# A change to a kernel

A Trainium2 kernel in Tile for eight cores. Each change is traced through the code before it is run; then its result is given, and at the end why.

## The inputs

From the reference program:

~~~python
kernel_name = 'mk_seq_postln_d1_jaxref_r8_995574'
_drawn_inputs = setup_float32
def setup_float32(seed: int=0):
    np.random.seed(seed)
    _w = jnp.asarray
    def _L0_attn_setup():
        import jax, jax.numpy as jnp
        import numpy as np
        B, S, DM = (2, 256, 256)
        H, KVH, HD = (16, 4, 128)
        REP = H // KVH
        ROPE_BASE = 10000.0
        EPS = 1e-06
        def _rope_tables(seq_len, dim):
            inv_freq = 1.0 / ROPE_BASE ** (jnp.arange(0, dim, 2, dtype=jnp.float32) / dim)
            t = jnp.arange(seq_len, dtype=jnp.float32)
            freqs = jnp.outer(t, inv_freq)
            emb = jnp.concatenate([freqs, freqs], -1)
            return (jnp.cos(emb), jnp.sin(emb))
        def _rotate_half(x):
            d = x.shape[-1] // 2
            return jnp.concatenate([-x[..., d:], x[..., :d]], axis=-1)
        key = jax.random.key(0)
        k0, k1, k2, k3, k4 = jax.random.split(key, 5)
        w = lambda k, o, i: jax.random.normal(k, (o, i), jnp.float32) * (1.0 / np.sqrt(i))
        return {'x': jax.random.normal(k0, (B, S, DM), jnp.float32), 'Wq': w(k1, H * HD, DM), 'Wk': w(k2, KVH * HD, DM), 'Wv': w(k3, KVH * HD, DM), 'Wo': w(k4, DM, H * HD)}
    _L0_attn_in = _L0_attn_setup()
    def _L0_ffn_setup():
        import jax, jax.numpy as jnp
        import numpy as np
        D_MODEL = 256
        HIDDEN = int(2 * D_MODEL * 4 / 3)
        def ternary_quant(w):
            s = jnp.mean(jnp.abs(w))
            q = jnp.clip(jnp.round(w / s), -1.0, 1.0) * s
            return w + jax.lax.stop_gradient(q - w)
        key = jax.random.key(0)
        k0, k1, k2, k3 = jax.random.split(key, 4)
        x = jax.random.normal(k0, (4, 512, D_MODEL), dtype=jnp.float32)
        std_in = 1.0 / np.sqrt(D_MODEL)
        std_h = 1.0 / np.sqrt(HIDDEN)
        w1 = jax.random.uniform(k1, (HIDDEN, D_MODEL), jnp.float32, -std_in, std_in)
        w3 = jax.random.uniform(k2, (HIDDEN, D_MODEL), jnp.float32, -std_in, std_in)
        w2 = jax.random.uniform(k3, (D_MODEL, HIDDEN), jnp.float32, -std_h, std_h)
        return {'x': x, 'w1': w1, 'w3': w3, 'w2': w2}
    _L0_ffn_in = _L0_ffn_setup()
    _d = {'L0_attn_x': _L0_attn_in['x'], 'L0_attn_Wq': _L0_attn_in['Wq'], 'L0_attn_Wk': _L0_attn_in['Wk'], 'L0_attn_Wv': _L0_attn_in['Wv'], 'L0_attn_Wo': _L0_attn_in['Wo'], 'L0_ffn_w1': _L0_ffn_in['w1'], 'L0_ffn_w3': _L0_ffn_in['w3'], 'L0_ffn_w2': _L0_ffn_in['w2']}
    _x0 = _d['L0_attn_x']
    _d['L0_attn_x'] = jax.random.normal(jax.random.fold_in(jax.random.key(0), 1), (1, 1024, 256), dtype=_x0.dtype)
    del _x0
    return _d
def setup_float32(seed=0):
    import zlib
    import numpy as np
    out = dict(_drawn_inputs(seed))
    spreads = {}
    factors = {}
    for name, (base, spread) in spreads.items():
        noise = np.random.default_rng([zlib.crc32(name.encode()), seed]).standard_normal(out[name].shape)
        drawn = base * np.exp(spread * noise) if base else spread * noise
        out[name] = jnp.asarray(drawn.astype(out[name].dtype))
    for name, factor in factors.items():
        out[name] = (out[name] * factor).astype(out[name].dtype)
    return out
def setup_inputs():
    return {k: jnp.asarray(v).astype(jnp.bfloat16) for k, v in setup_float32(0).items()}
~~~

## The kernel

This version passes the check below.

~~~python
from contextlib import ExitStack
import ml_dtypes
import numpy as np
from concourse import bass, mybir
from concourse.libnrt import PhysicalAddress, get_dma_mask_from_physical, logical_to_physical_core_id
BF = mybir.dt.bfloat16
F32 = mybir.dt.float32
AF = mybir.ActivationFunctionType
ALU = mybir.AluOpType
AX = mybir.AxisListType
G = [list(range(8))]
HEADS = ("core_a", "core_b")
HID = 682
WIN = 86
ENG = {'KtEa': 'ACT', 'Krawb': 'DVE', 'KtEb': 'ACT', 'mn0': 'DVE', 'mk0': 'ACT', 'ot0': 'ACT', 'oT0': 'DVE', 'mn1': 'DVE', 'ot1': 'ACT', 'oT1': 'DVE', 'yE1': 'DVE', 'ot2': 'ACT', 'oT2': 'DVE', 'yE2': 'DVE', 'mn3': 'DVE', 'mk3': 'ACT', 'ot3': 'ACT', 'oT3': 'DVE'}
ORDER = """
Kpb Kpa Krawb WvT Krawa Kuwb WvE Kyb Kuwa Vp Keb Kya Kminb VE WqT Wm Kfb Kea Wt WqA Kmina Ktb Kfa We WqD Kta KtEb Wab P1
KtEa St raw1 P2 EB Se Sr E1 uw1 raw2 P0 run uw2 Y1 raw0 tps Y2 e1 uw0 S1 P3 e2 mn1 tot f1 raw3 mn2 SC1 uw3 Y0 mk1 e0
half f2 mq1 n1 AV1 mn0 n0 Y3 f0 SC2 dr1 n2 e3 SC0 mk2 mk0 mn3 mq2 AV2 ot1 f3 mq0 dr2 SC3 T1 t2 mk3 AV0 oT1 ot2 t1 mq3
WO1 dr0 t0 ot0 T2 yE1 Ew AV3 oT2 E21 WO2 dr3 T0 ot3 yE2 oT0 E22 WO0 T3 yE0 oT3 E20 WO3 yE3 E23
"""
def input_shard_spec():
    return {
        "L0_attn_x": (None, "hbm", None),
        "L0_attn_Wq": (HEADS, None),
        "L0_attn_Wk": (HEADS, None),
        "L0_attn_Wv": (HEADS, None),
        "L0_attn_Wo": (None, HEADS),
    }
def _tables():
    bf = ml_dtypes.bfloat16
    inv = 1.0 / 10000.0 ** (np.arange(0, 128, 2, dtype=np.float32) / 128.0)
    ang = np.arange(1024, dtype=np.float32)[None, :] * np.concatenate([inv, inv])[:, None].astype(np.float32)
    cs = np.stack([np.cos(ang), np.sin(ang)], 1)
    cs = cs.reshape(128, 2, 2, 512).transpose(2, 0, 1, 3)
    ident = np.eye(128, dtype=np.float32)
    rotT = np.zeros((128, 128), np.float32)
    for f in range(64):
        rotT[f + 64, f] = -1.0
        rotT[f, f + 64] = 1.0
    mask = np.triu(np.ones((128, 128), np.float32))
    perm = np.zeros((128, 128), np.float32)
    for t in range(128):
        perm[t, (t % 4) * 32 + t // 4] = 1.0
    consts = np.concatenate([ident, rotT, mask, perm], 1)
    tab = np.zeros((128, 8), np.float32)
    tab[:, 0:8] = 1.0
    tab[0:6, 7] = 0.0
    tab[WIN:, :] = 0.0
    return np.ascontiguousarray(cs).astype(bf), consts.astype(bf), tab
def _route(arm, rank):
    base = arm.logical - arm.logical % 8
    src, dst = (logical_to_physical_core_id(base + r, arm.node_id_4, trn_type="TRN2") for r in (arm.logical % 8, rank))
    to = PhysicalAddress.from_phys(dst)
    return to.rid, to.pnc, get_dma_mask_from_physical(src, dst)
def _split_engines(masks, each):
    got, taken = {}, 0
    for i in sorted(range(len(masks)), key=lambda i: masks[i].bit_count()):
        free = [e for e in range(16) if (masks[i] & ~taken) >> e & 1][:each]
        assert len(free) == each
        got[i] = sum(1 << e for e in free)
        taken |= got[i]
    return [got[i] for i in range(len(masks))]
def kernel(tc, ins, outs):
    nc = tc.nc
    x, Wq, Wk, Wv, Wo = (ins["L0_attn_" + n] for n in ("x", "Wq", "Wk", "Wv", "Wo"))
    w1, w3, w2 = (ins["L0_ffn_" + n] for n in ("w1", "w3", "w2"))
    out = outs[0]
    cs_np, consts_np, tab_np = _tables()
    cs_d = nc.inline_tensor(cs_np, "rope_cs")
    consts_d = nc.inline_tensor(consts_np, "mat_consts")
    tab_d = nc.inline_tensor(tab_np, "core_tab")
    with ExitStack() as st:
        pool = st.enter_context(tc.sbuf_pool(name="sbuf", bufs=1))
        wk = st.enter_context(tc.sbuf_pool(name="work", bufs=2))
        pp = st.enter_context(tc.psum_pool(name="ps", bufs=2))
        p1 = st.enter_context(tc.psum_pool(name="ps1", bufs=1))
        st.enter_context(tc.manual_schedule())
        xT = pool.tile([128, 2, 512], BF, name="xT")
        wkT = pool.tile([128, 2, 128], BF, name="wkT")
        wvT = pool.tile([128, 2, 128], BF, name="wvT")
        wqT = pool.tile([128, 2, 512], BF, name="wqT")
        woT = pool.tile([128, 4, 256], BF, name="woT")
        cs = pool.tile([128, 2, 512], BF, name="cs")
        con = pool.tile([128, 256], BF, name="con")
        con2 = pool.tile([128, 256], BF, name="con2")
        tab = pool.tile([128, 8], F32, name="tab")
        xres = pool.tile([128, 256], BF, name="xres")
        w13n = pool.tile([96, 2, 256], BF, name="w13n")
        w2n = pool.tile([32, 8, 96], BF, name="w2n")
        wvn = pool.tile([128, 256], BF, name="wvn")
        wqn = pool.tile([128, 4, 256], BF, name="wqn")
        zt = pool.tile([128, 512], BF, name="zt")
        v = pool.tile([128, 4, 130], BF, name="v")
        S = pool.tile([128, 4, 130], BF, name="S")
        smine = pool.tile([128, 130], BF, name="smine")
        emine = pool.tile([128, 3], F32, name="emine")
        eps5 = pool.tile([128, 1], F32, name="eps5")
        ones = pool.tile([128, 128], F32, name="ones")
        ysend = pool.tile([128, 4, 256], BF, name="ysend")
        act0 = pool.tile([128, 1], BF, name="act0")
        nc.sync.dma_start_transpose(out=xT[:], in_=x[0])
        nc.sync.dma_start_transpose(out=wkT[:], in_=Wk[:, :])
        nc.sync.dma_start_transpose(out=woT[:], in_=Wo[:, :])
        nc.scalar.dma_start(out=con[:], in_=consts_d[:, 0:256])
        nc.scalar.dma_start(out=tab[:], in_=tab_d[:, :])
        nc.scalar.dma_start(out=wvn[:], in_=Wv[:, :])
        nc.scalar.dma_start(out=wqn[:], in_=Wq.rearrange("(h p) d -> p h d", p=128))
        nc.scalar.dma_start(out=con2[:], in_=consts_d[:, 256:512])
        nc.vector.memset(zt[:], 0.0)
        nc.vector.memset(w13n[64:96, :, :], 0.0)
        nc.vector.memset(w2n[:], 0.0)
        nc.vector.memset(v[:, :, 128:130], 1.0)
        nc.vector.memset(smine[:], 0.0)
        nc.vector.memset(eps5[:], 1e-5)
        pid_g = nc.gpsimd.partition_id()
        nc.gpsimd.dma_start(out=cs[:], in_=cs_d[bass.ds(pid_g % 2, 1)].rearrange("o p a t -> p (o a) t"))
        last = HID - WIN
        w_start = nc.s_assert_within(pid_g * WIN - (pid_g // 7) * (7 * WIN - last), 0, last,
                                     skip_runtime_bounds_check_because="86 pid - 6 [pid = 7] lies in 0..596")
        nc.gpsimd.dma_start(out=w13n[0:WIN, 0, :], in_=w1[bass.ds(w_start, WIN), :])
        nc.gpsimd.dma_start(out=w13n[0:WIN, 1, :], in_=w3[bass.ds(w_start, WIN), :])
        w2r = w2[bass.ds(pid_g * 32, 32), :]
        nc.gpsimd.dma_start(out=w2n[:, 0:7, 0:WIN], in_=w2r[:, 0:7 * WIN].rearrange("p (r i) -> p r i", r=7))
        nc.gpsimd.dma_start(out=w2n[:, 7, 6:WIN], in_=w2r[:, 7 * WIN:HID])
        nc.gpsimd.memset(ones[:], 1.0)
        nc.gpsimd.memset(S[:, 0, :], 0.0)
        nc.scalar.activation(out=act0[:], in_=v[:, 0, 128:129], func=AF.Ln)
        pid_v = nc.vector.partition_id()
        pid_s = nc.sync.partition_id()
        nc.sync.dma_start(out=xres[:], in_=x[0].rearrange("(p i) f -> p i f", i=4)[:, bass.ds(pid_s // 2, 1), :].rearrange("p o f -> p (o f)"))
        ident, rotT, mask, perm = con[:, 0:128], con[:, 128:256], con2[:, 0:128], con2[:, 128:256]
        eall = pool.tile([128, 8, 3], F32, name="eall")
        w13all = pool.tile([128, 768, 2, 2], BF, name="w13all")
        w2all = pool.tile([128, 8, 192], BF, name="w2all")
        yall = pool.tile([128, 4, 256], BF, name="yall")
        every = pool.tile([128, 8, 256], BF, name="every")
        kf = pool.tile([128, 512], BF, name="kf")
        kt = pool.tile([128, 4, 128], BF, name="kt")
        qf = pool.tile([128, 4, 4, 128], BF, name="qf")
        wT = pool.tile([128, 576], BF, name="wT")
        run = pool.tile([128, 3, 129], F32, name="run")
        tot = pool.tile([128, 3], F32, name="tot")
        half = pool.tile([128, 3], F32, name="half")
        nhalf = pool.tile([128, 3], F32, name="nhalf")
        fin = pool.tile([128, 1], F32, name="fin")
        neg = pool.tile([128, 576], BF, name="neg")
        qw13 = pool.tile([128, 96, 2, 2], BF, name="qw13")
        qw2 = pool.tile([128, 192], BF, name="qw2")
        ps_x = p1.tile([128, 512], F32, name="ps_x")
        w_ps, den_ps = ps_x[:, 0:256], ps_x[:, 256:272].rearrange("p (c h) -> p c h", c=4)
        ps_m = p1.tile([128, 2, 4, 128], BF, name="ps_m")
        turn = [0]
        def m_half():
            turn[0] ^= 1
            return ps_m[:, turn[0], :, :]
        def warm(n, lhsT, rhs):
            for _ in range(n):
                d = pp.tile([128, 512], F32, name="ps_blk")
                nc.tensor.matmul(d[:], lhsT=lhsT, rhs=rhs, start=True, stop=True)
        warm(6, zt[:, 0:128], zt[:])
        def evac(on, out, in_):
            if on == "ACT":
                nc.scalar.activation(out=out, in_=in_, func=AF.Copy)
            else:
                nc.vector.tensor_copy(out=out, in_=in_)
        T, ops = {}, {}
        def op(f):
            ops[f.__name__.rstrip('_')] = f
            return f
        def rope_ops(sfx, src, dst, cs_ap, n, names, heads):
            n_raw, n_uw, n_y, n_e, n_min, n_f = names
            def raw():
                T["raw" + sfx] = r = wk.tile([128, n], BF, name=f"raw{n}")
                evac(ENG.get(n_raw, "ACT"), r[:], src())
            def uw():
                T["uw" + sfx] = t = wk.tile([128, 2, n], BF, name=f"uw{n}")
                r = T["raw" + sfx][:]
                o, i = t[:], r.unsqueeze(1).to_broadcast([128, 2, n])
                if heads:
                    o = t[:].rearrange("p a (h t) -> p a h t", h=4)
                    i = r.rearrange("p (h t) -> p h t", h=4).unsqueeze(1).to_broadcast([128, 2, 4, 128])
                nc.vector.tensor_tensor(out=o, in0=i, in1=cs_ap, op=ALU.mult)
            def y():
                T["y" + sfx] = t = pp.tile([128, 512], F32, name="ps_y")
                nc.tensor.matmul(t[:, 0:n], lhsT=ident, rhs=T["uw" + sfx][:, 0, :], start=True, stop=False)
                nc.tensor.matmul(t[:, 0:n], lhsT=rotT, rhs=T["uw" + sfx][:, 1, :], start=False, stop=True)
            def e():
                T["e" + sfx] = t = wk.tile([128, n], BF, name=f"e{n}")
                nc.scalar.activation(out=t[:], in_=T["y" + sfx][:, 0:n], func=AF.Exp)
            def mn():
                t = T["e" + sfx]
                if ENG.get(n_min, "DVE" if n < 512 else "POOL") == "DVE":
                    nc.vector.tensor_scalar(out=t[:], in0=t[:], scalar1=1.0, scalar2=None, op0=ALU.min)
                else:
                    nc.gpsimd.tensor_scalar(out=t[:], in0=t[:], scalar1=1.0, scalar2=None, op0=ALU.min)
            def f():
                nc.vector.scalar_tensor_tensor(out=dst, in0=T["y" + sfx][:, 0:n], scalar=1.0, in1=T["e" + sfx][:], op0=ALU.add, op1=ALU.max)
            for name, fn in zip(names, (raw, uw, y, e, mn, f)):
                ops[name] = fn
        for i, sfx in enumerate("ab"):
            sl = slice(i * 256, (i + 1) * 256)
            def kp(sfx=sfx, sl=sl):
                T["kps" + sfx] = t = pp.tile([128, 512], F32, name="ps_blk")
                for k in range(2):
                    nc.tensor.matmul(t[:, 0:256], lhsT=wkT[:, k, :], rhs=xT[:, k, sl], start=k == 0, stop=k == 1)
            def ktr(sfx=sfx, i=i):
                T["ktp" + sfx] = t = m_half()
                for c in range(2):
                    o = (2 * i + c) * 128
                    nc.tensor.transpose(t[:, c, :], kf[:, o:o + 128], ident)
            def kte(sfx=sfx, i=i):
                evac(ENG.get("KtE" + sfx, "DVE"), kt[:, 2 * i:2 * i + 2, :], T["ktp" + sfx][:, 0:2, :])
            ops["Kp" + sfx], ops["Kt" + sfx], ops["KtE" + sfx] = kp, ktr, kte
            rope_ops("k" + sfx, lambda sfx=sfx: T["kps" + sfx][:, 0:256], kf[:, sl], cs[:, :, sl], 256,
                     [n + sfx for n in ("Kraw", "Kuw", "Ky", "Ke", "Kmin", "Kf")], False)
        @op
        def WqT():
            T["wqp"] = t = pp.tile([128, 2, 512], BF, name="ps_blk")
            for k in range(2):
                for h in range(4):
                    nc.tensor.transpose(t[:, k, h * 128:(h + 1) * 128], wqn[:, h, k * 128:(k + 1) * 128], ident)
        @op
        def WqA():
            evac("ACT", wqT[:, 0, :], T["wqp"][:, 0, :])
        @op
        def WqD():
            evac("DVE", wqT[:, 1, :], T["wqp"][:, 1, :])
        @op
        def WvT():
            T["wvp"] = t = m_half()
            for k in range(2):
                nc.tensor.transpose(t[:, k, :], wvn[:, k * 128:(k + 1) * 128], ident)
        @op
        def WvE():
            evac(ENG.get("WvE", "DVE"), wvT[:], T["wvp"][:, 0:2, :])
        @op
        def Vp():
            T["vps"] = t = pp.tile([128, 4, 128], F32, name="ps_blk")
            for c in range(4):
                for k in range(2):
                    nc.tensor.matmul(t[:, c, :], lhsT=xT[:, k, c * 128:(c + 1) * 128], rhs=wvT[:, k, :], start=k == 0, stop=k == 1)
        @op
        def VE():
            evac("ACT", v[:, :, 0:128], T["vps"][:])
        @op
        def Wm():
            nc.vector.tensor_scalar(out=w13n[:], in0=w13n[:], scalar1=tab[0:96, bass.ds(pid_v, 1)], scalar2=None, op0=ALU.mult)
        @op
        def Wt():
            T["wps"] = t = pp.tile([128, 1024], BF, name="ps_blk")
            for i in range(2):
                for k in range(2):
                    o = (i * 2 + k) * 96
                    nc.tensor.transpose(t[:, o:o + 96], w13n[:, i, k * 128:(k + 1) * 128], ident[0:96, 0:96])
            for j in range(6):
                nc.tensor.transpose(t[:, 384 + j * 32:416 + j * 32], w2n[:].rearrange("p r i -> p (r i)")[:, j * 128:(j + 1) * 128], ident[0:32, 0:32])
        @op
        def We():
            evac("ACT", wT[:], T["wps"][:, 0:576])
        @op
        def Wab():
            nc.vector.tensor_reduce(out=emine[:], in_=wT[:].rearrange("p (a b) -> p a b", a=3), op=ALU.add,
                                    axis=AX.X, apply_absolute_value=True)
        @op
        def St():
            T["stt"] = t = pp.tile([128, 512], F32, name="ps_av")
            for c in range(4):
                nc.tensor.matmul(t[:, 0:129], lhsT=kt[:, c, :], rhs=v[:, c, 0:129], start=c == 0, stop=c == 3)
        @op
        def Se():
            nc.vector.tensor_copy(out=smine[:, 0:129], in_=T["stt"][:, 0:129])
        @op
        def Sr():
            T["str"] = t = pp.tile([128, 512], F32, name="ps_av")
            for n in (1, 2, 3):
                for c in range(n):
                    nc.tensor.matmul(t[:, (n - 1) * 129:n * 129], lhsT=kt[:, c, :], rhs=v[:, c, 0:129], start=c == 0, stop=c == n - 1)
        @op
        def run_():
            evac("ACT", run[:], T["str"][:, 0:387].rearrange("p (a b) -> p a b", a=3))
        cc = st.enter_context(tc.collective(replica_groups=G, shared_outs=[S[:, 0, :], eall[:], w13all[:], w2all[:], yall[:], every[:]], sems=7))
        sem_s, sem_e, sem_w, sem_w2, sem_y, sem_o, sem_o2 = cc.sems
        @op
        def E1():
            for arm in tc.SwitchCoreId([mybir.EngineType.Pool], n=256):
                me = arm.logical % 8
                rid, pnc, mask_ = _route(arm, me ^ 1)
                if me % 2 == 0:
                    cc.remote_dma(S[:, 0, :], smine[:], remote_sem=sem_s, pid=pnc, routing_id=rid, dma_engine_mask=mask_)
                else:
                    cc.wait_inc(sem_s, mask_.bit_count(), acquire=[S[:, 0, :]])
        @op
        def EB():
            inc = cc.remote_dma_broadcast_einops(eall[:], emine[:], remote_sem=sem_e, repeat="R p f -> S p R f")
            cc.wait_inc(sem_e, inc, acquire=[eall[:]])
        @op
        def S1():
            e = nc.gpsimd if ENG.get("S1", "POOL") == "POOL" else nc.vector
            e.tensor_tensor(out=S[:, 1:4, 0:129], in0=run[:], in1=S[:, 0:1, 0:129].to_broadcast([128, 3, 129]), op=ALU.add)
        @op
        def tps():
            T["tps"] = t = w_ps
            nc.tensor.matmul(t[:, 0:24], lhsT=ones[:], rhs=eall[:], start=True, stop=True)
        @op
        def tot_():
            nc.vector.tensor_reduce(out=tot[:], in_=T["tps"][:, 0:24].rearrange("p (r a) -> p a r", a=3), op=ALU.add, axis=AX.X)
        @op
        def half_():
            nc.gpsimd.tensor_scalar(out=half[:], in0=tot[:], scalar1=0.5 / (HID * 256), scalar2=None, op0=ALU.mult)
            nc.gpsimd.tensor_scalar(out=nhalf[:], in0=tot[:], scalar1=-0.5 / (HID * 256), scalar2=None, op0=ALU.mult)
        for i in range(3):
            sl = slice(i * 192, (i + 1) * 192)
            def less(i=i, sl=sl):
                (nc.vector if ENG.get(f"n{i}", "POOL") == "DVE" else nc.gpsimd).tensor_scalar(out=neg[:, sl], in0=wT[:, sl], scalar1=nhalf[:, i:i + 1], scalar2=None, op0=ALU.is_lt)
            def tern(i=i, sl=sl):
                o, a, b = qw2[:], wT[:, sl], neg[:, sl]
                if i < 2:
                    o = qw13[:, :, i, :].rearrange("p n k -> p k n")
                    a, b = (t.rearrange("p (k n) -> p k n", k=2) for t in (a, b))
                nc.vector.scalar_tensor_tensor(out=o, in0=a, scalar=half[:, i:i + 1], in1=b, op0=ALU.is_gt, op1=ALU.subtract)
            ops[f"n{i}"], ops[f"t{i}"] = less, tern
        @op
        def Ew():
            w13r = w13all[:].rearrange("p (r n) i k -> p r (n i k)", r=8)
            inc = cc.remote_dma_broadcast_einops(w13r, qw13[:].rearrange("p n i k -> p (n i k)"), remote_sem=sem_w, repeat="R p f -> S p R f")
            cc.wait_inc(sem_w, inc, acquire=[w13r])
            inc = cc.remote_dma_broadcast_einops(w2all[:], qw2[:], remote_sem=sem_w2, repeat="R p f -> S p R f")
            cc.wait_inc(sem_w2, inc, acquire=[w2all[:]])
            nc.gpsimd.tensor_tensor(out=fin[:], in0=half[:, 0:1], in1=half[:, 1:2], op=ALU.mult)
            nc.gpsimd.tensor_tensor(out=fin[:], in0=fin[:], in1=half[:, 2:3], op=ALU.mult)
            nc.gpsimd.tensor_scalar(out=fin[:], in0=fin[:], scalar1=4.0, scalar2=None, op0=ALU.mult)
        def chunk_ops(c):
            sl = slice(c * 128, (c + 1) * 128)
            def P():
                T["P", c] = t = pp.tile([128, 4, 128], F32, name="ps_blk")
                for h in range(4):
                    for k in range(2):
                        nc.tensor.matmul(t[:, h, :], lhsT=wqT[:, k, h * 128:(h + 1) * 128], rhs=xT[:, k, sl], start=k == 0, stop=k == 1)
            rope_ops(f"q{c}", lambda: T["P", c][:].rearrange("p h t -> p (h t)"), qf[:, c, :, :].rearrange("p h t -> p (h t)"),
                     cs[:, :, sl].unsqueeze(2).to_broadcast([128, 2, 4, 128]), 512,
                     [f"{n}{c}" for n in ("raw", "uw", "Y", "e", "mn", "f")], True)
            def SC():
                T["SC", c] = t = pp.tile([128, 4, 128], F32, name="ps_blk")
                nc.tensor.matmul(t[:], lhsT=kf[:, sl], rhs=qf[:, c, :, :], start=True, stop=True)
            def mk():
                T["A", c] = t = wk.tile([128, 4, 128], BF, name="A")
                if ENG.get(f"mk{c}", "DVE") == "DVE":
                    nc.vector.tensor_tensor(out=t[:], in0=T["SC", c][:], in1=mask.unsqueeze(1).to_broadcast([128, 4, 128]), op=ALU.mult)
                else:
                    T["A0", c] = a = wk.tile([128, 4, 128], BF, name="A0")
                    evac("ACT", a[:], T["SC", c][:])
            def mq():
                if ENG.get(f"mk{c}", "DVE") != "DVE":
                    nc.gpsimd.tensor_tensor(out=T["A", c][:], in0=T["A0", c][:], in1=mask.unsqueeze(1).to_broadcast([128, 4, 128]), op=ALU.mult)
            def AV():
                T["av", c] = t = pp.tile([128, 4, 128], F32, name="ps_av")
                A = T["A", c]
                for h in range(4):
                    nc.tensor.matmul(t[:, h, :], lhsT=qf[:, c, h, :], rhs=S[:, c, 0:128], start=True, stop=False)
                    nc.tensor.matmul(t[:, h, :], lhsT=A[:, h, :], rhs=v[:, c, 0:128], start=False, stop=True)
                for h in range(4):
                    nc.tensor.matmul(den_ps[:, c, h:h + 1], lhsT=qf[:, c, h, :], rhs=S[:, c, 128:129], start=True, stop=False)
                    nc.tensor.matmul(den_ps[:, c, h:h + 1], lhsT=A[:, h, :], rhs=v[:, c, 128:129], start=False, stop=True)
            def dr():
                den = wk.tile([128, 4], F32, name="den")
                nc.vector.tensor_scalar(out=den[:], in0=den_ps[:, c, :], scalar1=1e-6, scalar2=None, op0=ALU.add)
                T["rec", c] = t = wk.tile([128, 4], F32, name="rec")
                nc.vector.reciprocal(out=t[:], in_=den[:])
            def ot():
                T["ot", c] = t = wk.tile([128, 4, 128], BF, name="o_tok")
                if ENG.get(f"ot{c}", "ACT") == "DVE":
                    nc.vector.tensor_tensor(out=t[:], in0=T["av", c][:], in1=T["rec", c][:].unsqueeze(2).to_broadcast([128, 4, 128]), op=ALU.mult)
                else:
                    for h in range(4):
                        nc.scalar.activation(out=t[:, h, :], in_=T["av", c][:, h, :], func=AF.Copy, scale=T["rec", c][:, h:h + 1])
            def TT():
                T["otp", c] = t = m_half()
                for h in range(4):
                    nc.tensor.transpose(t[:, h, :], T["ot", c][:, h, :], perm)
            def oT():
                T["oT", c] = t = wk.tile([128, 4, 128], BF, name="oT")
                evac(ENG.get(f"oT{c}", "ACT"), t[:], T["otp", c])
            def WO():
                T["yp", c] = t = w_ps
                for h in range(4):
                    nc.tensor.matmul(t, lhsT=T["oT", c][:, h, :], rhs=woT[:, h, :], start=h == 0, stop=h == 3)
            def yE():
                evac(ENG.get(f"yE{c}", "ACT"), ysend[:, c, :], T["yp", c])
            def E2():
                for arm in tc.SwitchCoreId([mybir.EngineType.Pool], n=256):
                    me = arm.logical % 8
                    to = [_route(arm, 2 * i + me % 2) for i in range(4)]
                    cc.remote_dma_fused([
                        bass.RemoteDMATransfer(
                            dma_engine_mask=engines,
                            srcs=[ysend[i * 32:(i + 1) * 32, c, :]],
                            dsts=[bass.Dst(yall[c * 32:(c + 1) * 32, me // 2, :], rid=rid, pnc=pnc, write_sem=sem_y.sem)],
                            alu_op=bass.HOSTGEN_ALU_COPY)
                        for i, ((rid, pnc, _), engines) in enumerate(zip(to, _split_engines([m for _, _, m in to], 4)))])
            for f, n in ((P, "P"), (SC, "SC"), (mk, "mk"), (mq, "mq"), (AV, "AV"), (dr, "dr"), (ot, "ot"), (TT, "T"), (oT, "oT"), (WO, "WO"), (yE, "yE"), (E2, "E2")):
                ops[f"{n}{c}"] = f
        for c in range(4):
            chunk_ops(c)
        order = ORDER.split()
        assert sorted(order) == sorted(ops), set(ops) ^ set(order)
        for name in order:
            ops[name]()
        cc.wait_inc(sem_y, 4 * 4 * 4, acquire=[yall[:]])
        oT = T["oT", int(order[-1][-1])]
        warm(4, ident, oT[:].rearrange("p h t -> p (h t)"))
        def ln_stats(src):
            st6 = wk.tile([128, 6], F32, name="st6")
            nc.vector.bn_stats(out=st6[:], in_=src)
            mv = wk.tile([128, 2], F32, name="mv")
            nc.vector.bn_aggr(out=mv[:], in_=st6[:])
            lv = wk.tile([128, 1], F32, name="lv")
            nc.scalar.activation(out=lv[:], in_=mv[:, 1:2], func=AF.Ln, bias=eps5[:])
            rs = wk.tile([128, 1], F32, name="rs")
            nc.scalar.activation(out=rs[:], in_=lv[:], func=AF.Exp, scale=-0.5)
            return mv[:, 0:1], rs[:]
        zp = pp.tile([128, 256], F32, name="ps_y")
        nc.tensor.matmul(zp[:], lhsT=ident, rhs=xres[:], start=True, stop=False)
        for r in range(4):
            nc.tensor.matmul(zp[:], lhsT=ident, rhs=yall[:, r, :], start=False, stop=r == 3)
        mean, rs = ln_stats(zp[:])
        nc.scalar.activation(out=act0[:], in_=rs, func=AF.Tanh)
        warm(3, ident, oT[:].rearrange("p h t -> p (h t)"))
        x1b = pool.tile([128, 256], BF, name="x1b")
        nc.vector.tensor_scalar(out=x1b[:], in0=zp[:], scalar1=mean, scalar2=rs, op0=ALU.subtract, op1=ALU.mult)
        xtp = m_half()[:, 0:2, :]
        for k in range(2):
            nc.tensor.transpose(xtp[:, k, :], x1b[:, k * 128:(k + 1) * 128], ident)
        x1T = pool.tile([128, 2, 128], BF, name="x1T")
        nc.vector.tensor_copy(out=x1T[:], in_=xtp)
        x1 = pool.tile([128, 256], F32, name="x1")
        nc.vector.tensor_scalar(out=x1[:], in0=zp[:], scalar1=mean, scalar2=rs, op0=ALU.subtract, op1=ALU.mult)
        x1l = pool.tile([128, 256], BF, name="x1l")
        nc.vector.tensor_tensor(out=x1l[:], in0=x1[:], in1=x1b[:], op=ALU.subtract)
        hps = {}
        for b in range(2):
            for i in (1, 0):
                hps[i, b] = hp = pp.tile([128, 3, 128], F32, name="ps_blk" if b == 0 else "ps_y")
                for j in range(3):
                    jj = b * 3 + j
                    for k in range(2):
                        nc.tensor.matmul(hp[:, j, :], lhsT=w13all[:, jj * 128:(jj + 1) * 128, i, k], rhs=x1T[:, k, :], start=k == 0, stop=k == 1)
        fp = pp.tile([128, 512], F32, name="ps_av")[:, 0:256]
        nc.tensor.matmul(fp, lhsT=ident, rhs=x1b[:], start=True, stop=False)
        nc.tensor.matmul(fp, lhsT=ident, rhs=x1l[:], start=False, stop=False)
        p = pool.tile([128, 6, 128], BF, name="p")
        pt = pool.tile([128, 6, 128], BF, name="pt")
        w2r = lambda j: w2all[:, :, j * 32:(j + 1) * 32]
        ths = []
        for b in range(2):
            h3s = wk.tile([128, 3, 128], BF, name="h3s")
            nc.scalar.activation(out=h3s[:], in_=hps[1, b][:], func=AF.Copy, scale=fin[:])
            th = wk.tile([128, 3, 128], BF, name="th")
            nc.scalar.activation(out=th[:], in_=hps[0, b][:], func=AF.Tanh, scale=half[:, 0:1])
            bs = slice(b * 3, b * 3 + 3)
            nc.vector.tensor_tensor(out=p[:, bs, :], in0=hps[0, b][:], in1=h3s[:], op=ALU.mult)
            nc.vector.tensor_tensor(out=pt[:, bs, :], in0=p[:, bs, :], in1=th[:], op=ALU.mult)
            ths.append(th)
            for q in (p, pt):
                for j in range(b * 3, b * 3 + 3):
                    nc.tensor.matmul(fp, lhsT=q[:, j, :], rhs=w2r(j), start=False, stop=q is pt and j == 5)
        nc.scalar.activation(out=act0[:], in_=ones[:, 0:1], func=AF.Ln)
        mean, rs = ln_stats(fp)
        xo = pool.tile([128, 256], BF, name="xo")
        nc.vector.tensor_scalar(out=xo[:], in0=fp, scalar1=mean, scalar2=rs, op0=ALU.subtract, op1=ALU.mult)
        for i, sem in enumerate((sem_o, sem_o2)):
            sl = slice(i * 64, (i + 1) * 64)
            inc = cc.remote_dma_broadcast_einops(every[sl], xo[sl, :], remote_sem=sem, repeat="R p f -> S p R f")
            cc.wait_inc(sem, inc, acquire=[every[sl]])
            for g, eng in enumerate((nc.sync, nc.scalar)):
                eng.dma_start(out=out[0].rearrange("(g p i) f -> g p i f", g=2, i=4)[g, sl],
                              in_=every[sl].rearrange("p (i g) f -> p g i f", g=2)[:, g])
~~~

## The check

Each version is built for the chip and then run in the instruction-level simulator with its race detector on. The run must end, and the outputs must be finite and agree with the reference within bounds. A version can fail by a data race, a semaphore race, a deadlock, NaN or inf, wrong values, a read of memory that it has not written, or a refusal by the build. The simulator fills memory that was never written with NaN and refuses most reads of bytes that still belong to an earlier tile. Tile gives a tile its slot at its first write; tiles of one tag take their slots in the order in which the code first writes them, while other ready work may be reordered; a deadlock over slots is found when the kernel is built.

## Change 1, to the kernel above

~~~diff
--- before.py
+++ after.py
@@ -9,19 +9,19 @@
 ALU = mybir.AluOpType
 AX = mybir.AxisListType
 G = [list(range(8))]
-HEADS = ("core_a", "core_b")
+HEADS = ("core_b", "hbm")
 HID = 682
 WIN = 86
-ENG = {'KtEa': 'ACT', 'Krawb': 'DVE', 'KtEb': 'ACT', 'mn0': 'DVE', 'mk0': 'ACT', 'ot0': 'ACT', 'oT0': 'DVE', 'mn1': 'DVE', 'ot1': 'ACT', 'oT1': 'DVE', 'yE1': 'DVE', 'ot2': 'ACT', 'oT2': 'DVE', 'yE2': 'DVE', 'mn3': 'DVE', 'mk3': 'ACT', 'ot3': 'ACT', 'oT3': 'DVE'}
+ENG = {'Krawa': 'DVE', 'KtEa': 'ACT', 'WvE': 'ACT', 'n0': 'DVE', 'mn0': 'DVE', 'ot0': 'ACT', 'yE0': 'DVE', 'ot2': 'ACT', 'ot3': 'ACT'}
 ORDER = """
-Kpb Kpa Krawb WvT Krawa Kuwb WvE Kyb Kuwa Vp Keb Kya Kminb VE WqT Wm Kfb Kea Wt WqA Kmina Ktb Kfa We WqD Kta KtEb Wab P1
-KtEa St raw1 P2 EB Se Sr E1 uw1 raw2 P0 run uw2 Y1 raw0 tps Y2 e1 uw0 S1 P3 e2 mn1 tot f1 raw3 mn2 SC1 uw3 Y0 mk1 e0
-half f2 mq1 n1 AV1 mn0 n0 Y3 f0 SC2 dr1 n2 e3 SC0 mk2 mk0 mn3 mq2 AV2 ot1 f3 mq0 dr2 SC3 T1 t2 mk3 AV0 oT1 ot2 t1 mq3
-WO1 dr0 t0 ot0 T2 yE1 Ew AV3 oT2 E21 WO2 dr3 T0 ot3 yE2 oT0 E22 WO0 T3 yE0 oT3 E20 WO3 yE3 E23
+WqT Kpb WqA WvT Krawb WqD WvE Kpa Kuwb P0 Krawa Wm Kyb raw0 Kuwa P3 Keb Kya uw0 raw3 Vp Kea Kminb P1 uw3 VE Kmina raw1
+Kfb P2 Kfa Ktb uw1 Y0 raw2 Y3 KtEb e0 uw2 Wt e3 mn0 Kta f0 KtEa mn3 We St Y2 Se Wab SC0 e2 Sr E1 f3 EB run mn2 mk0 SC3
+Y1 mq0 mk3 AV0 e1 S1 mq3 f2 tps mn1 dr0 SC2 tot AV3 ot0 mk2 mq2 dr3 half T0 f1 ot3 n2 AV2 n0 n1 t0 SC1 oT0 dr2 T3 mk1
+oT3 WO0 mq1 t1 ot2 AV1 yE0 t2 E20 WO3 dr1 Ew T2 ot1 yE3 oT2 E23 T1 WO2 oT1 yE2 WO1 E22 yE1 E21
 """
 def input_shard_spec():
     return {
-        "L0_attn_x": (None, "hbm", None),
+        "L0_attn_x": (None, "core_a", None),
         "L0_attn_Wq": (HEADS, None),
         "L0_attn_Wk": (HEADS, None),
         "L0_attn_Wv": (HEADS, None),
@@ -95,26 +95,25 @@
         S = pool.tile([128, 4, 130], BF, name="S")
         smine = pool.tile([128, 130], BF, name="smine")
         emine = pool.tile([128, 3], F32, name="emine")
-        eps5 = pool.tile([128, 1], F32, name="eps5")
         ones = pool.tile([128, 128], F32, name="ones")
+        mhalf = pool.tile([128, 1], F32, name="mhalf")
         ysend = pool.tile([128, 4, 256], BF, name="ysend")
         act0 = pool.tile([128, 1], BF, name="act0")
         nc.sync.dma_start_transpose(out=xT[:], in_=x[0])
         nc.sync.dma_start_transpose(out=wkT[:], in_=Wk[:, :])
         nc.sync.dma_start_transpose(out=woT[:], in_=Wo[:, :])
         nc.scalar.dma_start(out=con[:], in_=consts_d[:, 0:256])
+        nc.scalar.dma_start(out=wqn[:], in_=Wq.rearrange("(h p) d -> p h d", p=128))
+        nc.scalar.dma_start(out=wvn[:], in_=Wv[:, :])
         nc.scalar.dma_start(out=tab[:], in_=tab_d[:, :])
-        nc.scalar.dma_start(out=wvn[:], in_=Wv[:, :])
-        nc.scalar.dma_start(out=wqn[:], in_=Wq.rearrange("(h p) d -> p h d", p=128))
         nc.scalar.dma_start(out=con2[:], in_=consts_d[:, 256:512])
         nc.vector.memset(zt[:], 0.0)
         nc.vector.memset(w13n[64:96, :, :], 0.0)
         nc.vector.memset(w2n[:], 0.0)
         nc.vector.memset(v[:, :, 128:130], 1.0)
         nc.vector.memset(smine[:], 0.0)
-        nc.vector.memset(eps5[:], 1e-5)
         pid_g = nc.gpsimd.partition_id()
-        nc.gpsimd.dma_start(out=cs[:], in_=cs_d[bass.ds(pid_g % 2, 1)].rearrange("o p a t -> p (o a) t"))
+        nc.gpsimd.dma_start(out=cs[:], in_=cs_d[bass.ds(pid_g // 4, 1)].rearrange("o p a t -> p (o a) t"))
         last = HID - WIN
         w_start = nc.s_assert_within(pid_g * WIN - (pid_g // 7) * (7 * WIN - last), 0, last,
                                      skip_runtime_bounds_check_because="86 pid - 6 [pid = 7] lies in 0..596")
@@ -123,12 +122,13 @@
         w2r = w2[bass.ds(pid_g * 32, 32), :]
         nc.gpsimd.dma_start(out=w2n[:, 0:7, 0:WIN], in_=w2r[:, 0:7 * WIN].rearrange("p (r i) -> p r i", r=7))
         nc.gpsimd.dma_start(out=w2n[:, 7, 6:WIN], in_=w2r[:, 7 * WIN:HID])
+        nc.gpsimd.memset(mhalf[:], -0.5)
         nc.gpsimd.memset(ones[:], 1.0)
         nc.gpsimd.memset(S[:, 0, :], 0.0)
-        nc.scalar.activation(out=act0[:], in_=v[:, 0, 128:129], func=AF.Ln)
+        nc.scalar.activation(out=act0[:], in_=v[:, 0, 128:129], func=AF.Exp)
         pid_v = nc.vector.partition_id()
         pid_s = nc.sync.partition_id()
-        nc.sync.dma_start(out=xres[:], in_=x[0].rearrange("(p i) f -> p i f", i=4)[:, bass.ds(pid_s // 2, 1), :].rearrange("p o f -> p (o f)"))
+        nc.sync.dma_start(out=xres[:], in_=x[0].rearrange("(p i) f -> p i f", i=4)[:, bass.ds(pid_s % 4, 1), :].rearrange("p o f -> p (o f)"))
         ident, rotT, mask, perm = con[:, 0:128], con[:, 128:256], con2[:, 0:128], con2[:, 128:256]
         eall = pool.tile([128, 8, 3], F32, name="eall")
         w13all = pool.tile([128, 768, 2, 2], BF, name="w13all")
@@ -279,14 +279,14 @@
         @op
         def run_():
             evac("ACT", run[:], T["str"][:, 0:387].rearrange("p (a b) -> p a b", a=3))
-        cc = st.enter_context(tc.collective(replica_groups=G, shared_outs=[S[:, 0, :], eall[:], w13all[:], w2all[:], yall[:], every[:]], sems=7))
-        sem_s, sem_e, sem_w, sem_w2, sem_y, sem_o, sem_o2 = cc.sems
+        cc = st.enter_context(tc.collective(replica_groups=G, shared_outs=[S[:, 0, :], eall[:], w13all[:], w2all[:], yall[:], every[:]], sems=11))
+        sem_s, sem_e, sem_w, sem_w2, sem_y, sem_o, sem_o2, *sem_l = cc.sems
         @op
         def E1():
             for arm in tc.SwitchCoreId([mybir.EngineType.Pool], n=256):
                 me = arm.logical % 8
-                rid, pnc, mask_ = _route(arm, me ^ 1)
-                if me % 2 == 0:
+                rid, pnc, mask_ = _route(arm, me ^ 4)
+                if me < 4:
                     cc.remote_dma(S[:, 0, :], smine[:], remote_sem=sem_s, pid=pnc, routing_id=rid, dma_engine_mask=mask_)
                 else:
                     cc.wait_inc(sem_s, mask_.bit_count(), acquire=[S[:, 0, :]])
@@ -390,14 +390,15 @@
             def E2():
                 for arm in tc.SwitchCoreId([mybir.EngineType.Pool], n=256):
                     me = arm.logical % 8
-                    to = [_route(arm, 2 * i + me % 2) for i in range(4)]
+                    to = [_route(arm, me - me % 4 + i) for i in range(4)]
                     cc.remote_dma_fused([
                         bass.RemoteDMATransfer(
                             dma_engine_mask=engines,
                             srcs=[ysend[i * 32:(i + 1) * 32, c, :]],
-                            dsts=[bass.Dst(yall[c * 32:(c + 1) * 32, me // 2, :], rid=rid, pnc=pnc, write_sem=sem_y.sem)],
+                            dsts=[bass.Dst(yall[c * 32:(c + 1) * 32, me % 4, :], rid=rid, pnc=pnc, write_sem=sem_y.sem)],
                             alu_op=bass.HOSTGEN_ALU_COPY)
-                        for i, ((rid, pnc, _), engines) in enumerate(zip(to, _split_engines([m for _, _, m in to], 4)))])
+                        for i, ((rid, pnc, _), engines) in enumerate(zip(to, _split_engines([m for _, _, m in to], 4)))],
+                        local_sem=sem_l[c])
             for f, n in ((P, "P"), (SC, "SC"), (mk, "mk"), (mq, "mq"), (AV, "AV"), (dr, "dr"), (ot, "ot"), (TT, "T"), (oT, "oT"), (WO, "WO"), (yE, "yE"), (E2, "E2")):
                 ops[f"{n}{c}"] = f
         for c in range(4):
@@ -414,17 +415,15 @@
             nc.vector.bn_stats(out=st6[:], in_=src)
             mv = wk.tile([128, 2], F32, name="mv")
             nc.vector.bn_aggr(out=mv[:], in_=st6[:])
-            lv = wk.tile([128, 1], F32, name="lv")
-            nc.scalar.activation(out=lv[:], in_=mv[:, 1:2], func=AF.Ln, bias=eps5[:])
             rs = wk.tile([128, 1], F32, name="rs")
-            nc.scalar.activation(out=rs[:], in_=lv[:], func=AF.Exp, scale=-0.5)
+            nc.vector.tensor_scalar(out=mv[:, 1:2], in0=mv[:, 1:2], scalar1=1e-5, scalar2=None, op0=ALU.add)
+            nc.gpsimd.tensor_tensor(out=rs[:], in0=mv[:, 1:2], in1=mhalf[:], op=ALU.pow)
             return mv[:, 0:1], rs[:]
         zp = pp.tile([128, 256], F32, name="ps_y")
         nc.tensor.matmul(zp[:], lhsT=ident, rhs=xres[:], start=True, stop=False)
         for r in range(4):
             nc.tensor.matmul(zp[:], lhsT=ident, rhs=yall[:, r, :], start=False, stop=r == 3)
         mean, rs = ln_stats(zp[:])
-        nc.scalar.activation(out=act0[:], in_=rs, func=AF.Tanh)
         warm(3, ident, oT[:].rearrange("p h t -> p (h t)"))
         x1b = pool.tile([128, 256], BF, name="x1b")
         nc.vector.tensor_scalar(out=x1b[:], in0=zp[:], scalar1=mean, scalar2=rs, op0=ALU.subtract, op1=ALU.mult)
@@ -464,7 +463,6 @@
             for q in (p, pt):
                 for j in range(b * 3, b * 3 + 3):
                     nc.tensor.matmul(fp, lhsT=q[:, j, :], rhs=w2r(j), start=False, stop=q is pt and j == 5)
-        nc.scalar.activation(out=act0[:], in_=ones[:, 0:1], func=AF.Ln)
         mean, rs = ln_stats(fp)
         xo = pool.tile([128, 256], BF, name="xo")
         nc.vector.tensor_scalar(out=xo[:], in0=fp, scalar1=mean, scalar2=rs, op0=ALU.subtract, op1=ALU.mult)
@@ -472,6 +470,7 @@
             sl = slice(i * 64, (i + 1) * 64)
             inc = cc.remote_dma_broadcast_einops(every[sl], xo[sl, :], remote_sem=sem, repeat="R p f -> S p R f")
             cc.wait_inc(sem, inc, acquire=[every[sl]])
-            for g, eng in enumerate((nc.sync, nc.scalar)):
-                eng.dma_start(out=out[0].rearrange("(g p i) f -> g p i f", g=2, i=4)[g, sl],
-                              in_=every[sl].rearrange("p (i g) f -> p g i f", g=2)[:, g])
+            nc.sync.dma_start(out=out[0].rearrange("(g p i) f -> p g (i f)", g=2, i=4)[sl],
+                              in_=every[sl].rearrange("p (g i) f -> p g (i f)", g=2))
+        for c in range(4):
+            cc.wait_inc(sem_l[c], 16, acquire_for_writing=[ysend[:, c, :]], block_collective=True)
~~~

### Trace

1. Hunks in order.
- `HEADS` becomes core_b/hbm, and x is sharded by core_a.
- `ENG` moves engines: all `mk` to DVE, `n0` to DVE, `mn1`, `mn2`, `mn3` to Pool.
- `ORDER` is replaced. It touches tags ps_blk, ps_y, ps_av, raw512, uw512, e512, A, rec, o_tok, oT, and the tiles ps_x and ps_m.
- `eps5` goes and `mhalf` [128,1] F32 arrives. The scalar loads are reordered.
- cs is indexed by `pid_g // 4`, xres by `pid_s % 4`. The first ACT table hint is Exp.
- The collective takes 11 semaphores, four of them `sem_l`.
- E1 pairs `me ^ 4`. E2 targets the group of four and passes `local_sem=sem_l[c]`.
- ln_stats uses DVE add plus Pool pow. Two act0 hints are gone.
- The output is one sync DMA per half, followed by four waits on `sem_l`.

2. Do the shards agree with the indices? Before, hbm matched pid%2 and the heads matched pid//2, which makes pid = 4·core_a + 2·core_b + hbm. Now x's half is pid//4 and the head group is pid%4. Core 5 holds tokens 512..1023 and head group 1, and reads cs index 1. Shapes per core stay 512 tokens, 512 rows of Wq and 128 rows of Wk.

3. State exchange. Cores 0..3 send to 4..7, first half to second half with the same heads. Core 1 sends to 5, while core 5 waits for `mask_.bit_count()` of its own reverse route. The mask function's body is not printed, so equality of the two counts is not shown by a line. Cores 0..3 keep the zeros of `memset(S[:, 0, :], 0.0)`.

4. E2 rows. perm sends token t to column (t%4)*32+t//4. For me=6 the destinations are 4,5,6,7; slice i goes to core 4+i, in `yall[c*32:(c+1)*32, 2, :]`. Row 32c+q on core 4+i is token 4(32c+q)+i of the half. xres reads i=pid%4 under `"(p i) f -> p i f"`, the same token. Arrivals on sem_y are 4 sources × 4 chunks × 4 engines = 64, the waited value. `_split_engines` asserts four free engines each; the masks are not printed.

5. Output. Core r=4g+i owns tokens 512g+4p+i. `every` as `"p (g i) f -> p g (i f)"` matches `"(g p i) f -> p g (i f)"`. Both (i f) merges are contiguous, and partitions stay in dim 0. For p=70, r=5 the row is 512+280+1=793 on both sides. The first DMA covers p 0..63, the second 64..127, so the output is complete.

6. Local semaphores. Each `sem_l[c]` serves one fused send of 4 transfers × 4 engines = 16, and each wait is for 16. One semaphore per chunk leaves no other increment to meet it. The waits sit after every send, so they do not hold any of them back.

7. ln_stats operands. mv[:,1:2] and mhalf are SBUF F32 [128,1]. mhalf is written by `nc.gpsimd.memset(mhalf[:], -0.5)` before use, and no Pool operand lies in PSUM. (var+1e-5)^-0.5 equals the former Exp(-0.5 Ln). The Trainium skill does not say whether pow is taken by Pool's tensor_tensor, so a small risk stays. eps5 has no remaining reader.

8. Shared PSUM tiles. m_half turns are WvT 1, Ktb 0, Kta 1, T0 0, T3 1, T2 0, T1 1, xtp 0. WvE precedes Kta, KtEb precedes T0, KtEa precedes T3, oT0 precedes T2, oT3 precedes T1, oT2 precedes xtp. In w_ps: tps, tot, WO0, yE0, WO3, yE3, WO2, yE2, WO1, yE1; each reader precedes the next writer. The den groups clear has_written bits in that bank, but each WO and AV group is issued whole on PE, so no group is open when another starts.

9. ps_blk, two slots: WqT, Kpb, Kpa, P0, P3, Vp, P1, P2, Wt, SC0, SC3, SC2, SC1. Kpa follows WqA and WqD; P0 follows Krawb; P3 follows Krawa; Vp follows raw0; P1 follows raw3; P2 follows VE; Wt follows raw1; SC0 follows raw2; SC3 follows We; SC2 follows mk0; SC1 follows mk3. Every reuse comes after the last reader.

10. ps_y: Kyb, Kya, Y0, Y3, Y2, Y1. Y0 follows Kfb, Y3 follows Kfa, Y2 follows f0, Y1 follows f3. ps_av: AV0 follows Se, AV3 follows run, AV2 follows ot0, AV1 follows ot3.

11. Work tags. raw512 is raw0, raw3, raw1, raw2: raw1 follows uw0 and raw2 follows uw3. e512: e2 follows f0, e1 follows f3. A: mk2 follows AV0, mk1 follows AV3. rec: dr2 follows ot0, dr1 follows ot3. o_tok: ot2 follows T0, ot1 follows T3. oT: oT2 follows WO0, oT1 follows WO3.

12. uw512 remains, written as uw0, uw3, uw1, uw2 in two slots. uw1 is the third tile and needs uw0's slot. The reader of uw0 is Y0: `rhs=T["uw" + sfx][:, 0, :]` and `[:, 1, :]`. The order reads `Kfa Ktb uw1 Y0 raw2 Y3`. So uw1's first write is issued before Y0, the last reader of the tile it must displace. uw3's slot is held as well, since Y3 comes later still. At uw1 neither slot is free.

13. Can Y0 pass it? uw1 is on DVE and Y0 on PE, so separate hardware queues alone would form no cycle: Y0 needs only uw0 and the slot freed by Kfb. But the code runs under `tc.manual_schedule()`, where the written order is the schedule. If that order is taken as one sequence, uw1 waits for a release that depends on Y0, and Y0 is not reached until uw1 is placed. Whether the manual order is global or per engine is not printed. In the earlier order the same tag runs uw1, uw2, `Y1`, then uw0, with the reader first, and uw3 comes after Y2. This is the only inversion among all the rings.

14. Remaining data order. f2 precedes SC2, f1 precedes SC1, S1 precedes AV3, half precedes n and t, t2 precedes Ew, and each yE precedes its E2. The last token E21 makes the warm operand `T["oT", 1]`, still live.

15. Weighing. Index algebra, semaphores and output layout close. The leading fault is uw1 asking for a third uw512 slot before Y0 has been issued, which would be found as a slot deadlock at build. Lesser risks are Pool's pow and the unprinted route masks. Should the order bind only within each engine, the version would likely pass, its riskiest new access being the read of S on cores 4..7, closed by `cc.wait_inc(sem_s, ...)`. The forecast is a deadlock.

Verdict before the run: it deadlocks (chance of passing: 36 in 100).

### Result

The version passed the check.

## Why change 1 passed

A near version was refused by the build:

~~~text
AssertionError: tensor_scalar on nc.gpsimd: op0=add and op1=pow must each be one of bypass, add, subtract, mult, max, min, is_equal, is_gt, is_ge, is_le, is_lt, the Pool engine's TENSOR_SCALAR op set (neuron-cc: NCC_IXCG966 "Instruction engine check failed (Pool)"; a bit-vector op pair is a Vector-engine-only form there, NCC_IBIR766). not_equal and the bit-vector ops run on nc.vector.tensor_scalar; divide, pow, mod and abs_max on neither engine's tensor_scalar
~~~

From that version to this one (the hunks that bear on the fault; 7 others are left out):

~~~diff
--- before.py
+++ after.py
@@ -97,4 +97,5 @@
         emine = pool.tile([128, 3], F32, name="emine")
         ones = pool.tile([128, 128], F32, name="ones")
+        mhalf = pool.tile([128, 1], F32, name="mhalf")
         ysend = pool.tile([128, 4, 256], BF, name="ysend")
         act0 = pool.tile([128, 1], BF, name="act0")
@@ -122,4 +123,5 @@
         nc.gpsimd.dma_start(out=w2n[:, 0:7, 0:WIN], in_=w2r[:, 0:7 * WIN].rearrange("p (r i) -> p r i", r=7))
         nc.gpsimd.dma_start(out=w2n[:, 7, 6:WIN], in_=w2r[:, 7 * WIN:HID])
+        nc.gpsimd.memset(mhalf[:], -0.5)
         nc.gpsimd.memset(ones[:], 1.0)
         nc.gpsimd.memset(S[:, 0, :], 0.0)
@@ -415,5 +417,6 @@
             nc.vector.bn_aggr(out=mv[:], in_=st6[:])
             rs = wk.tile([128, 1], F32, name="rs")
-            nc.gpsimd.tensor_scalar(out=rs[:], in0=mv[:, 1:2], scalar1=1e-5, scalar2=-0.5, op0=ALU.add, op1=ALU.pow)
+            nc.vector.tensor_scalar(out=mv[:, 1:2], in0=mv[:, 1:2], scalar1=1e-5, scalar2=None, op0=ALU.add)
+            nc.gpsimd.tensor_tensor(out=rs[:], in0=mv[:, 1:2], in1=mhalf[:], op=ALU.pow)
             return mv[:, 0:1], rs[:]
         zp = pp.tile([128, 256], F32, name="ps_y")
~~~

The easiest place to break was the new rsqrt in `ln_stats`. The near version wrote `nc.gpsimd.tensor_scalar(... scalar2=-0.5, op0=ALU.add, op1=ALU.pow)`. The build refused it, because `pow` is outside Pool's TENSOR_SCALAR op set. This rule comes from the message, which puts `pow` on neither engine's tensor_scalar.

This version does the add on `nc.vector.tensor_scalar`, with `op0=ALU.add` alone. The power goes through `nc.gpsimd.tensor_tensor(out=rs[:], in0=mv[:, 1:2], in1=mhalf[:], op=ALU.pow)`. `mhalf` is a [128,1] F32 SBUF tile, filled by `nc.gpsimd.memset(mhalf[:], -0.5)` before its first read. The Trainium skill's GPSIMD page bars operands in PSUM, and none is there. That Pool's tensor_tensor takes `pow` is shown by the passing build, not by a page. No run on the chip is shown.

The slot ring of the 512-wide `uw` tiles also holds. `uw1` on VectorE waits for `Y0` on TensorE. `Y0` needs `uw0`, already computed, and the `ps_y` slot freed by `Kfb`, which VectorE executes before `uw1`. TensorE's earlier `P2` waits only for `VE`, and `Ktb` for `Kfb`. No wait leads back to `uw1`, so there is no cycle.

The trace in hindsight. Steps 12 and 13 went wrong. Step 12 found that `uw1` stands before `Y0` in `Kfa Ktb uw1 Y0 raw2 Y3`, which is true. Step 13 then took the written order as one sequence across engines and let that carry the forecast, although it had itself observed that separate queues "would form no cycle".

An inversion in the text is no deadlock unless a wait, the written order on an engine or a tag's order of first writes leads back. The check's own statement says that a slot is given at first write, and that other ready work may be reordered while tiles of one tag keep their order. Following `Y0`'s needs (`uw0`, ident, the slot freed by `Kfb`) would have shown that all come before `uw1` on VectorE or lie on other engines.

Step 15 therefore ranked the faults wrongly. The place that deserved the weight was step 7, where the legality of `pow` stayed open. The slot and index counts in steps 2, 5 and 8 to 11 recount correctly. Step 1 has a small slip: `mn2` was in neither `ENG`, so by the default for 512 columns it ran on Pool already, and only `mn1` and `mn3` moved there.

To carry over. When a reordered schedule writes a tile before the text frees its slot, follow the releasing instruction's own waits engine by engine, together with the written order on each engine and the order of first writes within each tag, and call it a deadlock only if one of these returns to the blocked write. When arithmetic moves to Pool, check the op against the instruction form, since tensor_scalar refuses `pow` where tensor_tensor was accepted.
